# A change to a kernel

A Trainium2 kernel in raw Bass. Each change is traced through the code before it is run; then its result is given, and at the end why.

## The inputs

From the reference program:

~~~python
kernel_name = 'mk_seq_postln_d1_jaxref_r8_d91f28'
~~~

The reference program's inputs, by name, type and shape:

~~~text
L0_attn_x: float32 [8, 512, 256]
L0_attn_w_qkv: float32 [256, 768]
L0_attn_w_out: float32 [256, 256]
L0_ffn_gate_w: float32 [16, 256]
L0_ffn_gate_b: float32 [16]
L0_ffn_w1: float32 [16, 176, 256]
L0_ffn_b1: float32 [16, 176]
L0_ffn_w2: float32 [16, 256, 176]
L0_ffn_b2: float32 [16, 256]
L0_ffn_w3: float32 [16, 176, 256]
L0_ffn_b3: float32 [16, 176]
L0_ffn_ws1: float32 [352, 256]
L0_ffn_bs1: float32 [352]
L0_ffn_ws2: float32 [256, 352]
L0_ffn_bs2: float32 [256]
L0_ffn_ws3: float32 [352, 256]
L0_ffn_bs3: float32 [352]
~~~

## The kernel

This version passes the check below. Parts that the changes do not touch are left out, as marked.

~~~python
from contextlib import ExitStack
import numpy as np
import concourse.bass as bass
from concourse import mybir
P = 128
B, S, D = 8, 512, 256
HEADS, HD = 16, 16
E, H, HS, TOP_K = 16, 176, 352, 6
KD = D // P
QT = S // P
GH = 4
NG = HEADS // GH
# ... lines 13 to 17 left out
FILLS = 11
T_ALL = B * S
PAY = 276
ID_COL = D + E
CAP = T_ALL + P
UNUSED_ROW = E * CAP
BLOCKS = 208
UNROLL = 8
HK = H // 2
UP, W2_AT = 2 * H, 4 * H
W_COLS = W2_AT + 2 * D
W_E = 2 * W_COLS
BIAS_AT, BIAS_K, DOWN_K = 96, 98, 100
ST = 3
HALF = 2
HT_TOK = HALF * P
HALVES = T_ALL // HT_TOK
HC1 = 10
T1 = ST * HC1
T_SH = ST * HALVES
# ... lines 38 to 40 left out
TWO_ONES = float(np.array([0x3F803F80], np.uint32).view(np.float32)[0])
ABOVE_ALL = 3.3e38
PROB_FILLS = [(kt, (2 * pair + i,)) for kt in (0, 1) for pair in range(2) for i in range(2)] + [
# ... lines 44 to 50 stand in the diff
)
FILLS_OF_SUB = [
    [2, 1, 2, 2, 0, 2, 0, 2],
# ... lines 54 to 94 left out
QK = NEXT_BATCH[:4]
# ... lines 96 to 110 left out
EPILOGUE_AT = {2: ("t0", "t1"), 4: ("p0", "p1"), 6: ("x0", "x1"), 8: ("r",), 10: ("d",)}
NORMALIZE_TILE, SOFTMAX_TILE, STORE_X1_TILE, RANK_TILE = 5, 9, 8, 10
SCATTERS_UP_TO_INVERSE = 9
# ... lines 114 to 122 stand in the diff
SPLIT_FIRST_X1_AT = (3, 4)
CLEARED, CONSTS = 10, 15
GAP, GAP2 = 352, 3160
# ... lines 126 to 130 left out
def has(b, g, stage):
    first, last = isinstance(b, int) and b == 0, isinstance(b, int) and b == B - 1
# ... lines 133 to 138 left out
def fill_no(b, key):
    if isinstance(b, int) and b == 0:
        return fill_of(len(PROLOGUE) + MISC_FIRST.index(key) + 1)
    keys = list(MISC)
    if isinstance(b, int) and b == B - 1:
# ... lines 144 to 148 left out
assert len(MISC) % 2 == 0
def epilogue_fill(stage):
    return fill_of(FILLS_BEFORE_EPILOGUE + EPILOGUE.index(stage) + 1)
def postln_layer(nc, xT, x, wqk, wv, wo, gw, gb, ws, we, b13, b2s, out):
    fp32, f32r, bf16 = mybir.dt.float32, mybir.dt.float32r, mybir.dt.bfloat16
    i32, u32 = mybir.dt.int32, mybir.dt.uint32
# ... lines 155 to 161 stand in the diff
        return where.enter_context(nc.sbuf_tensor(name, shape, dt))
    def sa(name, shape, dt=fp32):
        return sb(name, shape, dt, phase_a)
    with ctx:
        x1_d = nc.dram_tensor("x1_d", (T_ALL + P, D), fp32).ap()
        z_d = nc.dram_tensor("z_d", (T_ALL + P, D), fp32).ap()
# ... lines 168 to 175 left out
        bias = sb("bias13", [P, 2, ST])
        b2_rows = sb("b2_rows", [P, D])
        select = sb("select", [P, P], f32r)
        row_mask = sb("row_mask", [P, 1])
# ... lines 180 to 184 left out
        combine = sb("combine", [P, UNROLL])
        tokens = sb("tokens", [P, UNROLL], u32)
# ... lines 187 to 198 left out
        values = [sa(f"values{n}", [P, QT, HEADS, 32]) for n in range(2)]
# ... lines 200 to 226 left out
        before = sa("before", [P, P], bf16)
# ... lines 228 to 248 left out
        index = [sa(f"index{n}", [P, QT * TOP_K], u32) for n in range(2)]
        raw0 = probs[0][:].rearrange("p h t -> p (h t)")
        wqk_raw, wv_raw, wo_raw = raw0[:, 0:1024], raw0[:, 1024:1536], raw0[:, 1536:2048]
        phase_a.close()
        w_raw = [sb(f"w_raw{n}", [P, W_COLS], where=phase_w) for n in range(2)]
        phase_w.close()
        xb_hi = [sb(f"xb_hi{n}", [P, KD, P], f32r) for n in range(2)]
        xb_lo = [sb(f"xb_lo{n}", [P, KD, P], f32r) for n in range(2)]
        hb = [sb(f"hb{n}", [P, H]) for n in range(2)]
# ... lines 258 to 263 stand in the diff
        X1T = [sb(f"x1T_{n}", [P, 2, KD, HT_TOK], f32r) for n in range(2)]
        w_shared = sb("ws_hi_lo", [P, ST, 2, 6, P], f32r)
        W = [w_shared[:, :, n] for n in range(2)]
        z_sb = [sb(f"z_sb{n}", [P, HALF, D], where=phase_z) for n in range(2)]
        x1T_raw = [sb(f"x1T_raw{n}", [P, KD, HT_TOK], where=phase_z) for n in range(2)]
        phase_z.close()
        y_sb = [sb(f"y_sb{n}", [P, D]) for n in range(4)]
        xb = [sb(f"xb{n}", [P, PAY]) for n in range(4)]
        w_all = sb("we_hi_lo", [P, E, 2, W_COLS], f32r, phase_b)
        w_flat = w_all[:].rearrange("p e n c -> p (e n c)")
        phase_b.close()
# ... lines 275 to 278 left out
        fin_mv = sb("fin_mv", [P, HALVES, HALF, 2])
        fin_var = sb("fin_var", [P, HALVES, HALF])
        fin_rstd = sb("fin_rstd", [P, HALVES, HALF])
# ... lines 282 to 288 stand in the diff
        PROLOGUE_BANKS = [psum[:, n, :] for n in (0, 1, 2, 3, 6, 7)]
        uv_ps = [psum[:, n, :] for n in range(2)]
        y_ps = [psum[:, 4 + n, :] for n in range(2)]
        xt_ps = [psum[:, n, :] for n in (2, 6)]
        ht_ps = [psum[:, n, :] for n in (3, 7)]
        tables_ps = psum[:, 3, :]
# ... lines 295 to 313 left out
        sm_free = sem("sm_free")
# ... lines 315 to 332 left out
        index_done = sem("index_done")
        scattered = [sem(f"scattered{n}") for n in range(2)]
        table_step = sem("table_step")
        pad_rows_done = sem("pad_rows_done")
        pad_stored = sem("pad_stored")
        blocks_full = sem("blocks_full")
        blocks_done = sem("blocks_done")
        tables_loaded = sem("tables_loaded")
# ... lines 341 to 344 left out
        small_loaded = sem("small_loaded")
        z_set = sem("z_set")
        wt_hi = sem("wt_hi")
# ... lines 348 to 353 stand in the diff
        uv_tile_full = sem("uv_tile_full")
        gated_done = sem("gated_done")
        hidden_done = sem("hidden_done")
        h_hi_done = sem("h_hi_done")
        h_lo_done = sem("h_lo_done")
        down_done = sem("down_done")
# ... lines 360 to 372 left out
        hb_ones = sem("hb_ones")
# ... lines 374 to 392 left out
        SCATTERS = QT * TOP_K
# ... lines 394 to 403 left out
        def split_x1_of(T):
            return T // ST + 1 if T % ST == 1 and T // ST + 1 < HALVES else None
        def tokens_of(rows, t):
            return rows[t * S:t * S + S].rearrange("(q p) d -> p q d", p=P)
        def settle(eng, passed):
            eng.sem_inc(passed, 1)
# ... lines 410 to 418 stand in the diff
            sp.dma_start(wqk_raw, wqk).then_inc(wqk_loaded, 16)
            sp.dma_start(xT_raw[:], xT[0]).then_inc(xT_loaded, 16)
            sp.dma_start(wv_raw, wv).then_inc(w_loaded, 16)
# ... lines 422 to 424 left out
            def load_stack(nb, par, n):
                dst, blocks = ((stack_q[par], Q_BLOCKS), (stack_k[par], K_BLOCKS))[n]
                bank, count = fill_no(nb - 1, key_of(QK[2 * n + 1]))
                for part, (ready, value) in enumerate(((misc_free[bank], count), (part_m_done, 4 * nb + 2 * n + 2),
# ... lines 429 to 439 left out
            def iteration(b, par):
                last = isinstance(b, int) and b == LAST
                first = isinstance(b, int) and b == 0
# ... lines 443 to 476 left out
            def load_w(i):
                if i >= 2:
                    sp.wait_ge(wt_lo, i - 1)
                if i < ST:
                    sp.dma_start(w_raw[i % 2][:, 0:6 * P], ws[i]).then_inc(wt_loaded[i % 2], 16)
                else:
                    sp.dma_start(w_raw[i % 2][:], we[W_ORDER[i - ST]]).then_inc(wt_loaded[i % 2], 16)
# ... lines 484 to 496 left out
            def store_pads():
                sp.wait_ge(pad_rows_done, 1)
                for e in range(0, E, 4):
# ... lines 500 to 502 left out
                    for r in rows:
                        sp.dma_start(xs_d[bass.ds(r, P), :], pad_block[:]).then_inc(pad_stored, 16)
            def load_tables():
                sp.wait_ge(blocks_done, 1)
                for q in range(4):
                    sp.dma_start(tables[0:1, q, :], table_rows[q:q + 1, :]).then_inc(tables_loaded, 16)
            def shared_tiles():
                for i in range(8, W_ON_SP):
# ... lines 511 to 516 stand in the diff
                    rows += nc.values_load_multi_w_load_instructions(
                        table[0:1, bass.ds(j0 + q, 4)], engines=[mybir.EngineType.SP], min_val=0,
                        max_val=UNUSED_ROW, skip_runtime_bounds_check_because="clamped to the unused row")[1]
                if first:
                    sp.wait_ge(pad_stored, 16 * (E + 1))
                    for n in range(2):
# ... lines 523 to 528 stand in the diff
                    sp.dma_start(xb[k % 4][:], xs_d[bass.ds(rows[k], P), :]).then_inc(xb_loaded[k % 4], 16)
            def load_final(i):
                rows = slice(i * HT_TOK, i * HT_TOK + HT_TOK)
                for dst, src in ((fin_x, x1_d), (fin_z, z_d)):
                    sp.dma_start(dst[i][:], src[rows].rearrange("(q p) d -> p q d", p=P)).then_inc(fin_loaded[i], 16)
# ... lines 534 to 541 left out
            for n, (dst, blocks) in enumerate(((stack_q[0], Q_BLOCKS), (stack_k[0], K_BLOCKS))):
                for bank in range(2):
                    sp.wait_ge(misc_free[bank], n + 1)
# ... lines 545 to 555 left out
            late = T_ALL + P - HC1 * HT_TOK
            sp.dma_start(z_d[HC1 * HT_TOK:T_ALL + P].rearrange("(q p) d -> p q d", p=P),
                         b2_rows[:].unsqueeze(1).to_broadcast([P, late // P, D])).then_inc(z_set, 16)
            sp.dma_start(x1_d[T_ALL:T_ALL + P], b2_rows[:]).then_inc(z_set, 16)
            sp.wait_ge(cleared, CLEARED)
            sp.wait_ge(consts, CONSTS)
            sp.dma_start(xs_d[UNUSED_ROW:UNUSED_ROW + P, :], pad_block[:]).then_inc(pad_stored, 16)
# ... lines 563 to 565 left out
            sp.wait_ge(tables_loaded, 64)
            by_blocks(sp, load_blocks)
            sp.wait_ge(y_full, BLOCKS)
            for hc in range(HC1 + 2, HALVES):
                load_x1T(hc)
            for n in range(2):
                sp.wait_ge(added[n], 16 * (BLOCKS // 2))
# ... lines 573 to 578 left out
        def _(pe):
            def fill(no, banks=shared):
                bank, count = no
                pe.wait_ge(misc_free[bank], count - 1)
                return banks[bank], misc_full[bank]
            def three_pass(dst, lhs, rhs):
                n = 0
                for k in range(KD):
                    for a, b in PARTS3:
                        last = nc.tensor.matmul(dst, lhs(a, k), rhs(b, k), start=n == 0, stop=n == 3 * KD - 1)
                        n += 1
# ... lines 590 to 598 stand in the diff
                    head = GH * g + h
                    dst = sm[bank][:, i * width:(i + 1) * width]
                    nc.tensor.matmul(dst, stack_q[par][0:STACK, head, qt * P:qt * P + P],
                                     stack_k[par][0:STACK, head, 0:width], start=True, stop=False)
                    last = nc.tensor.matmul(dst[:, width - P:width], ident_bf[:], causal[:], start=False, stop=True)
                last.then_inc(sm_full, 1)
            def scores(G, par, g, s):
                for f in PROB_FILLS_OF_SUB[s]:
                    kt, heads = PROB_FILLS[f]
                    n = SF * G + f
                    if not (isinstance(n, int) and n < ST_BANKS):
                        pe.wait_ge(exp_done, n - (ST_BANKS - 1))
                    width = S - kt * P
                    for i, h in enumerate(heads):
                        head = GH * g + h
                        last = nc.tensor.matmul(st[f % ST_BANKS][:, i * width:(i + 1) * width],
# ... lines 615 to 618 left out
            def attend(G, par, g, kt):
                if kt == 0 and not (isinstance(G, int) and G == 0):
                    pe.wait_ge(rows_used, G)
                pe.wait_ge(mask_done, 4 * G + (kt + 1))
                for j in range(GH):
                    last = nc.tensor.matmul(ov[32 * j:32 * j + 32, kt * P:S], values[par][:, kt, GH * g + j, :],
# ... lines 625 to 638 left out
            def transpose_max(misc, full, G, gpar):
                pe.wait_ge(sm_free, FILLS * G + FILLS)
# ... lines 641 to 647 left out
            def transpose_rows(misc, full, src, k):
                for qt in range(QT):
                    last = nc.tensor.transpose(misc[:, qt * P:qt * P + P], src[:, qt, k * P:k * P + P], ident[:])
# ... lines 651 to 681 left out
            def misc_stage(b, g, stage, bank, tp=0):
                misc, full = bank
# ... lines 684 to 703 left out
            def iteration(b, par):
                whole = isinstance(b, int)
# ... lines 706 to 737 left out
            for G in range(2):
                for f in range(FILLS):
                    scores_for_max(G, 0, G, f)
                    if (G, f) == (1, 1):
                        for bank in range(2):
                            pe.wait_ge(misc_free[bank], 3)
# ... lines 744 to 756 left out
            def shared_up(T):
                t, hc, n = T % ST, T // ST, T % 2
                if T < ST:
                    pe.wait_ge(wt_lo, t + 1)
                if t == 0:
                    pe.wait_ge(x1T_lo_done, hc + 1)
                if T in (T1, T1 + 1):
                    pe.wait_ge(hb_done, BLOCKS - 1 + T - T1)
                elif T >= 2:
                    pe.wait_ge(hidden_done, T - 1)
                src = X1T[hc % 2]
                for i in range(2):
                    last = three_pass(uv_ps[n][:, i * HT_TOK:(i + 1) * HT_TOK], lambda a, k: W[a][:, t, 2 * i + k, :],
                                      lambda b, k: src[:, b, k, :])
                last.then_inc(uv_tile_full, 1)
            def shared_down(T):
                t, hc, n = T % ST, T // ST, T % 2
                pe.wait_ge(h_lo_done, T + 1)
                if t == 0 and hc in (HC1, HC1 + 1):
                    pe.wait_ge(y_out, BLOCKS - 1 + hc - HC1)
                elif t == 0 and hc >= 2:
                    pe.wait_ge(z_done, hc - 1)
                for j in range(HALF):
                    for m, (a, b) in enumerate(PARTS3):
                        last = nc.tensor.matmul(
                            y_ps[hc % 2][:, j * D:j * D + D], (h_hi, h_lo)[a][n][:, j * P:j * P + P],
                            W[b][:, t, 4:6, :].rearrange("p d n -> p (d n)"),
                            start=t == 0 and j == 0 and m == 0, stop=t == ST - 1 and m == 2, skip_group_check=True)
                last.then_inc(down_done, 1)
# ... lines 786 to 797 left out
            def block_up(j0, k, at, first):
# ... lines 799 to 802 left out
                nc.tensor.matmul(uv, select[0:BIAS_K, :], w_flat[0:BIAS_K, bass.ds(at + W_COLS + W2_AT, UP)],
                                 start=True, stop=False)
                for d in range(KD):
                    for a, b in PARTS3:
                        last = nc.tensor.matmul(uv, (xb_hi, xb_lo)[a][k % 2][:, d, :],
                                                w_flat[:, bass.ds(at + b * W_COLS + d * UP, UP)], start=False,
# ... lines 809 to 818 left out
            def block_down(j0, k, at, early):
# ... lines 820 to 826 left out
                for d in range(KD):
                    for a, b in PARTS3:
                        rows = DOWN_K if (d, a, b) == (KD - 1, 0, 1) else HK
                        last = nc.tensor.matmul(y, (hb_hi, hb_lo)[a][k % 2][0:rows, d, :],
                                                w_flat[0:rows, bass.ds(at + b * W_COLS + W2_AT + d * D, D)],
# ... lines 832 to 834 left out
            def blocks(j0, first, last):
                ats = [] if first else [nc.snap(r, min_val=0, max_val=W_E * (E - 1)) for r in two_before]
                for q in range(0, UNROLL, 4):
                    ats += nc.values_load_multi_w_load_instructions(
                        offsets[0:1, bass.ds(j0 + q, 4)], engines=[mybir.EngineType.PE], min_val=0,
                        max_val=W_E * (E - 1), skip_runtime_bounds_check_because="an expert's number times a size")[1]
# ... lines 841 to 846 stand in the diff
                    if not (last and k >= UNROLL - 2):
                        x_rows(*moved(j0, k + 2))
                    if not (first and k < 2):
                        block_down(*moved(j0, k - 2), ats[k - 2] if k >= 2 else earlier[k], first)
                for r, at in zip(two_before, ats[UNROLL - 2:]):
                    nc.regs_mov(r, at)
            pe.wait_ge(exp_done, SF * NG * B)
            for T in range(T1):
# ... lines 855 to 859 left out
                    block_tables()
            shared_down(T1 - 2)
            shared_down(T1 - 1)
# ... lines 863 to 869 stand in the diff
            earlier = [nc.snap(r, min_val=0, max_val=W_E * (E - 1)) for r in two_before]
            end = BLOCKS - UNROLL
            shared_up(T1)
            block_hT(end, UNROLL - 1, False)
            block_down(end, UNROLL - 2, earlier[0], False)
            shared_up(T1 + 1)
            block_down(end, UNROLL - 1, earlier[1], False)
            for T in range(T1 + 2, T_SH):
# ... lines 878 to 882 left out
        def _(act):
            def copy(dst, src, scale=1.0):
                return nc.scalar.activation(dst, src, ACT.Copy, scale=scale)
            def probabilities(G, fills):
                for f in fills:
                    kt, heads = PROB_FILLS[f]
                    n, width = len(heads), S - kt * P
                    act.wait_ge(st_full, SF * G + (f + 1))
                    if not (isinstance(G, int) and G == 0):
                        act.wait_ge(pv_done, 4 * G + (kt - 3))
                    nc.scalar.activation(probs[kt][:, heads[0]:heads[0] + n, :],
                                         st[f % ST_BANKS][:, 0:n * width].rearrange("p (h t) -> p h t", h=n),
                                         ACT.Exp).then_inc(exp_done, 1)
            def split_w(i):
                e = W_ORDER[i - ST] if i >= ST else None
                if e == AFTER_SCORES:
                    act.wait_ge(st_full, SF * NG * B)
                if e == AFTER_ATTEND:
                    act.wait_ge(pv_done, 4 * NG * B)
# ... lines 902 to 916 stand in the diff
                else:
                    if i == ST:
                        act.wait_ge(mask_set, 3)
                    copy(w_all[:, e, 0, 0:W2_AT], w_raw[i % 2][:, 0:W2_AT])
                    copy(w_all[:, e, 0, W2_AT:W_COLS], w_raw[i % 2][:, W2_AT:W_COLS], row_mask[:, 0:1]).then_inc(
                        wt_hi, 1)
            def split_x(nb):
                act.wait_ge(xT_loaded, 16 * (nb + 1))
                copy(XT[0][:], xT_raw[:]).then_inc(xT_hi_done, 1)
            def transposed(misc, k):
                copy(t_hi[:, k, :], misc)
                return copy(t_raw[:, k, :], misc)
            def misc_stage(b, g, stage, no, misc=None):
# ... lines 930 to 932 left out
                bank, count = no
                act.wait_ge(misc_full[bank], count)
                if misc is None:
                    misc = shared[bank]
                if stage in QK:
# ... lines 938 to 940 left out
                    if tile == 0 and not (isinstance(b, int) and b == -1):
                        act.wait_ge(stack_loaded, 192 * (b + 1))
                    if not (isinstance(m, int) and m < 2):
                        act.wait_ge(part_l_done, m - 1)
                    copy(parts[tile // 2][0][:, tile % 2, :], misc, scale)
                    copy(rest[:, tile % 2, :], misc, scale).then_inc(misc_free[bank], 1)
                elif stage[0] == "v":
                    f = int(stage[1])
                    dst = values[(b + 1) % 2 if isinstance(b, int) else g][:, 2 * f:2 * f + 2, :, 0:HD]
                    copy(dst, misc.rearrange("p (q h d) -> p q h d", q=2, h=HEADS)).then_inc(misc_free[bank], 1)
                elif stage == "m":
                    G = 4 * b + (g + 1)
                    if not (isinstance(G, int) and G == 0):
                        act.wait_ge(shift_step, 3 * G)
                    if not (isinstance(G, int) and G < 2):
                        act.wait_ge(shift_loaded, 48 * (G - 1))
                    copy(shift_parts[(g + 1) % 2][0][:], misc[0:E, 0:P], -1.0)
                    copy(shift[:], misc[0:E, 0:P], -1.0).then_inc(misc_free[bank], 1)
                elif stage[0] == "t":
# ... lines 960 to 962 left out
                    transposed(misc, k).then_inc(misc_free[bank], 1)
                elif stage[0] == "x":
                    k = int(stage[1])
                    act.wait_ge(t_lo_done, 4 * t + (k + 1))
                    transposed(misc, k).then_inc(misc_free[bank], 1)
            def middle_part(nb, tile):
                act.wait_ge(rest_done, 4 * nb + (tile + 1))
                copy(parts[tile // 2][1][:, tile % 2, :], rest[:, tile % 2, :]).then_inc(part_m_done, 1)
            def read_attn(G):
                act.wait_ge(pv_done, 4 * G + 4)
                if not (isinstance(G, int) and G == 0):
                    act.wait_ge(recip_done, G)
                copy(attn_T[:], ov).then_inc(attn_T_done, 1)
# ... lines 976 to 978 left out
            def split_x1(hc):
                src, loaded, value = raw_x1T(hc)
                act.wait_ge(loaded, value)
                if hc >= 2 and hc != HC1 + 1:
                    act.wait_ge(uv_tile_full, ST * (hc - 1))
                copy(X1T[hc % 2][:, 0], src[:]).then_inc(x1T_hi_done, 1)
            def iteration(b, par):
                whole = isinstance(b, int)
                for g in range(NG):
                    G = 4 * b + g
                    for s in range(SUBS):
# ... lines 990 to 1001 left out
                        if whole and b == LAST and (g, s) in FIRST_W_AT:
                            split_w(FIRST_W_AT[g, s])
# ... lines 1004 to 1007 left out
            copy(WQK[0][:].rearrange("p k t m -> p (k t m)"), wqk_raw).then_inc(w_hi_done, 1)
            split_x(0)
            act.wait_ge(w_loaded, 32)
            copy(WV[0][:].rearrange("p k n -> p (k n)"), wv_raw).then_inc(w_hi_done, 1)
            copy(WO[0][:].rearrange("p k n -> p (k n)"), wo_raw).then_inc(w_hi_done, 1)
            act.wait_ge(gw_loaded, 32)
            copy(GW[:, :, 0:E], gw_raw[:]).then_inc(w_hi_done, 1)
# ... lines 1015 to 1027 left out
            def silu(T):
# ... lines 1029 to 1032 left out
                nc.scalar.activation(hidden[n][:], uv_ps[n][:, 0:HT_TOK], ACT.Silu,
                                     bias=bias[:, 0, T % ST:T % ST + 1]).then_inc(gated_done, 1)
            def high(T):
                act.wait_ge(hidden_done, T + 1)
                if T >= 2:
                    act.wait_ge(down_done, T - 1)
                copy(h_hi[T % 2][:], hidden[T % 2][:]).then_inc(h_hi_done, 1)
            def high_x(j0, k, early):
# ... lines 1041 to 1043 left out
                copy(xb_hi[k % 2][:], xt_ps[k % 2][:, 0:D].rearrange("p (d t) -> p d t", d=KD)).then_inc(x_hi_done, 1)
            def high_h(j0, k, early):
# ... lines 1046 to 1050 left out
                copy(hb_hi[k % 2][0:HK], ht_ps[k % 2][0:HK, 0:D].rearrange("p (d t) -> p d t", d=KD)).then_inc(
# ... lines 1052 to 1057 left out
            def weigh(j0, k, early):
# ... lines 1059 to 1061 left out
                    act.wait_ge(added[k % 2], 8 * j0 + 16 * (k // 2 - 1))
                elif k == 0:
                    for n in range(2):
# ... lines 1065 to 1070 stand in the diff
                        high_h(*moved(j0, k - 2), first)
                    if not (first and k < 3):
                        weigh(*moved(j0, k - 3), first)
# ... lines 1074 to 1079 stand in the diff
                for q in range(HALF):
                    last = nc.scalar.activation(fin_x[i][:, q, :], fin_x[i][:, q, :], ACT.Identity,
                                                bias=fin_shift[:, m, q:q + 1], scale=fin_rstd[:, m, q:q + 1])
                last.then_inc(fin_done, 1)
            act.wait_ge(small_loaded, 32)
            def load_x1T(hc):
# ... lines 1086 to 1088 left out
                if hc == HC1 + 1:
                    act.wait_ge(uv_tile_full, T1)
                act.dma_start(buf[:], x1T_of(hc)).then_inc(loaded, 16)
            def load_w(i):
                act.wait_ge(wt_lo, i - 1)
                act.dma_start(w_raw[i % 2][:], we[W_ORDER[i - ST]]).then_inc(wt_loaded[i % 2], 16)
# ... lines 1095 to 1102 left out
            for T in range(T1):
# ... lines 1104 to 1108 left out
                if T % ST == ST - 1 and T // ST + 3 < HC1 + 1:
                    load_x1T(T // ST + 3)
# ... lines 1111 to 1114 left out
                if T in W_ITEM_AT:
                    split_w(W_ITEM_AT[T])
                if T in W_LOAD_AT:
                    load_w(W_LOAD_AT[T])
                epilogue(T)
                if T >= 6 and T % ST == 0:
                    store_z((T - 6) // ST)
                if T == T1 - 1:
                    load_x1T(HC1 + 1)
                if T == STORE_X1_TILE:
# ... lines 1125 to 1139 stand in the diff
            silu(T1 + 1)
            high(T1)
            split_x1(HC1 + 1)
            weigh(end, UNROLL - 1, False)
            for T in range(T1 + 2, T_SH):
# ... lines 1145 to 1154 left out
        def _(dve):
            def split_w(i):
                dve.wait_ge(wt_hi, i + 1)
                if i < ST:
                    nc.vector.tensor_tensor(W[1][:, i],
                                            w_raw[i % 2][:, 0:6 * P].rearrange("p (s n) -> p s n", s=6),
                                            W[0][:, i].bitcast(fp32), ALU.subtract).then_inc(wt_lo, 1)
                else:
                    e = W_ORDER[i - ST]
                    nc.vector.tensor_tensor(w_all[:, e, 1, :], w_raw[i % 2][:], w_all[:, e, 0, :].bitcast(fp32),
                                            ALU.subtract).then_inc(wt_lo, 1)
            def low_x1(hc):
                src = raw_x1T(hc)[0]
                dve.wait_ge(x1T_hi_done, hc + 1)
                nc.vector.tensor_tensor(X1T[hc % 2][:, 1], src[:], X1T[hc % 2][:, 0].bitcast(fp32),
                                        ALU.subtract).then_inc(x1T_lo_done, 1)
            def maxima(G, g, f, gpar):
# ... lines 1172 to 1178 stand in the diff
                for qt in (2 * f, 2 * f + 1):
                    last = nc.vector.bn_stats(stats[:, qt, :], src[:, qt, 0:D])
                last.then_inc(step, 1)
# ... lines 1182 to 1186 left out
            def normalize(buf, done, tiles=range(QT)):
                for qt in tiles:
                    last = nc.vector.tensor_scalar(buf[:, qt, 0:D], buf[:, qt, 0:D], mean_var[:, qt, 0:1],
                                                   rstd[:, qt:qt + 1], ALU.subtract, ALU.mult)
                last.then_inc(done, 1)
            def misc_stage(b, tp, stage, no):
                t = b - 1
                if stage[0] == "p":
                    f = int(stage[1])
                    bank, count = no
                    dve.wait_ge(misc_full[bank], count)
                    if f == 0:
                        dve.wait_ge(xres_loaded, 16 * (t + 1))
                        if not (isinstance(t, int) and t < 2):
                            dve.wait_ge(scattered[tp], (t - tp) * (8 * SCATTERS))
                    nc.vector.tensor_tensor(x1p[tp][:, 2 * f:2 * f + 2, 0:D],
                                            banks_of(b)[bank].rearrange("p (q d) -> p q d", q=2),
                                            x_res[:, 2 * f:2 * f + 2, :], ALU.add).then_inc(misc_free[bank], 1)
# ... lines 1205 to 1207 left out
            def banks_of(b):
                return shared_late if isinstance(b, int) and b == B else shared
            def rest_of(nb, tile, no):
                dve.wait_ge(misc_free[no[0]], no[1])
                nc.vector.tensor_tensor(rest[:, tile % 2, :], rest[:, tile % 2, :],
                                        parts[tile // 2][0][:, tile % 2, :], ALU.subtract).then_inc(rest_done, 1)
            def low_x_of(nb):
                dve.wait_ge(xT_hi_done, nb + 1)
                nc.vector.tensor_tensor(XT[1][:], xT_raw[:], XT[0][:].bitcast(fp32), ALU.subtract).then_inc(
                    xT_lo_done, 1)
            def split_shift(G, gpar, no, step):
                high, mid, low = shift_parts[gpar]
                if step == 0:
                    dve.wait_ge(misc_free[no[0]], no[1])
                    nc.vector.tensor_tensor(shift_rest[:], shift[:], high[:], ALU.subtract).then_inc(shift_step, 1)
# ... lines 1223 to 1225 left out
                else:
                    dve.wait_ge(shift_step, 3 * G + 2)
                    nc.vector.tensor_tensor(low[:], shift_rest[:], mid[:], ALU.subtract).then_inc(shift_step, 1)
# ... lines 1229 to 1239 left out
            def route(t, tp, no, part):
# ... lines 1241 to 1248 left out
                elif part == 1:
# ... lines 1250 to 1252 left out
                    nc.vector.tensor_tensor(logits[:], logits[:], top[:].unsqueeze(2).to_broadcast([P, QT, E]),
                                            ALU.subtract).then_inc(router_step, 1)
# ... lines 1255 to 1272 left out
                else:
# ... lines 1274 to 1279 left out
                    if not (isinstance(t, int) and t < 2):
# ... lines 1281 to 1286 left out
            def rank(t, tp, no):
                bank, count = no
                full = banks_of(t + 1)[bank]
                dve.wait_ge(misc_full[bank], count)
# ... lines 1291 to 1293 left out
                nc.vector.tensor_tensor(carry[:], full[:, QT * E:QT * E + E], carry[:], ALU.add).then_inc(
                    misc_free[bank], 1)
# ... lines 1296 to 1302 left out
                nc.vector.tensor_scalar(index[tp][:].rearrange("p (q k) -> p q k", q=QT), top_place[:, :, 0:TOP_K],
                                        1.0, None, ALU.subtract).then_inc(index_done, 1)
            def expert_rows(no):
                dve.wait_ge(misc_free[no[0]], no[1])
                nc.vector.tensor_scalar(pad_rows[:], carry[0:1, :], 1.0, None, ALU.subtract).then_inc(pad_rows_done, 1)
                nc.vector.tensor_tensor(full_steps[:], carry[:].unsqueeze(2).to_broadcast([P, E, T_ALL // P]), step[:],
# ... lines 1309 to 1335 left out
            def block_tables():
                dve.wait_ge(blocks_full, 1)
                nc.vector.tensor_copy(table_rows[:], tables_ps[0:4, 0:P])
                nc.vector.tensor_copy(block_e[:], tables_ps[:, P:3 * P]).then_inc(blocks_done, 1)
            def iteration(b, par):
                whole = isinstance(b, int)
                for g in range(NG):
                    G = 4 * b + g
                    for s in range(SUBS):
# ... lines 1345 to 1372 left out
                        if whole and b == LAST and (g, s) in FIRST_W_AT:
                            split_w(FIRST_W_AT[g, s])
# ... lines 1375 to 1422 left out
            for n, ((hi, lo), raw, names) in enumerate(
# ... lines 1424 to 1426 left out
                nc.vector.tensor_tensor(lo[:].rearrange(names), raw, hi[:].bitcast(fp32).rearrange(names),
                                        ALU.subtract).then_inc(w_lo_done, 1)
                if n == 0:
                    dve.wait_ge(xT_hi_done, 1)
                    nc.vector.tensor_tensor(XT[1][:], xT_raw[:], XT[0][:].bitcast(fp32), ALU.subtract).then_inc(
                        xT_lo_done, 1)
            dve.wait_ge(w_hi_done, 4)
            nc.vector.tensor_tensor(GW[:, :, E:2 * E], gw_raw[:], GW[:, :, 0:E].bitcast(fp32),
                                    ALU.subtract).then_inc(w_lo_done, 1)
# ... lines 1436 to 1442 left out
            nc.vector.tensor_tensor(row_mask[:], scan_ones[:, 0:1], ident[:, BIAS_AT + 1:BIAS_AT + 2],
                                    ALU.subtract).then_inc(mask_set, 1)
            dve.wait_ge(mask_set, 2)
            nc.vector.tensor_tensor(row_mask[:], row_mask[:], ident[:, BIAS_AT + 3:BIAS_AT + 4],
                                    ALU.subtract).then_inc(mask_set, 1)
            ones(1)
            for G in range(2):
                for f in range(FILLS):
# ... lines 1451 to 1455 left out
            def hide(T):
                n = T % 2
                dve.wait_ge(gated_done, T + 1)
                nc.vector.scalar_tensor_tensor(hidden[n][:], uv_ps[n][:, HT_TOK:2 * HT_TOK],
                                               bias[:, 1, T % ST:T % ST + 1], hidden[n][:], ALU.add,
                                               ALU.mult).then_inc(hidden_done, 1)
            def low(T):
                dve.wait_ge(h_hi_done, T + 1)
                nc.vector.tensor_tensor(h_lo[T % 2][:], hidden[T % 2][:], h_hi[T % 2][:].bitcast(fp32),
                                        ALU.subtract).then_inc(h_lo_done, 1)
            def shared_out(hc):
                dve.wait_ge(down_done, ST * (hc + 1))
# ... lines 1468 to 1471 left out
            def low_x(j0, k, early):
                dve.wait_ge(x_hi_done, j0 + (k + 1))
                nc.vector.tensor_tensor(xb_lo[k % 2][:], xt_ps[k % 2][:, 0:D].rearrange("p (d t) -> p d t", d=KD),
                                        xb_hi[k % 2][:].bitcast(fp32), ALU.subtract).then_inc(x_lo_done, 1)
            def low_h(j0, k):
                dve.wait_ge(hb_hi_done, j0 + (k + 1))
                nc.vector.tensor_tensor(hb_lo[k % 2][0:HK], ht_ps[k % 2][0:HK, 0:D].rearrange("p (d t) -> p d t", d=KD),
                                        hb_hi[k % 2][0:HK].bitcast(fp32), ALU.subtract).then_inc(hb_lo_done, 1)
# ... lines 1480 to 1483 left out
                nc.vector.tensor_copy(tokens[:, k:k + 1], xb[k % 4][:, ID_COL:ID_COL + 1].bitcast(u32)).then_inc(
                    xb_used, 1)
            def block_hide(j0, k):
# ... lines 1487 to 1492 stand in the diff
                        low_h(*moved(j0, k - 2))
                    if not (last and k == UNROLL - 1):
# ... lines 1495 to 1500 stand in the diff
                if i >= HC1:
                    dve.wait_ge(down_done, ST * (i + 1))
                    nc.vector.tensor_tensor(fin_x[i][:], y_ps[i % 2].rearrange("p (q d) -> p q d", q=HALF), fin_x[i][:],
# ... lines 1504 to 1513 left out
                if m % 2:
                    two = slice(m - 1, m + 1)
# ... lines 1516 to 1518 left out
            def final_shift(k):
                two = slice(2 * k, 2 * k + 2)
# ... lines 1521 to 1523 left out
            def low_t(stage):
                no, k = epilogue_fill(stage), int(stage[1])
                dve.wait_ge(misc_free[no[0]], no[1])
                nc.vector.tensor_tensor(t_lo[:, k, :], t_raw[:, k, :], t_hi[:, k, :].bitcast(fp32),
                                        ALU.subtract).then_inc(t_lo_done, 1)
            for T in range(T1):
# ... lines 1530 to 1537 left out
                if T in W_ITEM_AT:
                    split_w(W_ITEM_AT[T])
                if T >= 5 and (T - 5) % ST == 0:
                    shared_out((T - 5) // ST)
# ... lines 1542 to 1549 stand in the diff
            end = BLOCKS - UNROLL
            low_h(end, UNROLL - 2)
            hide(T1)
            low_h(end, UNROLL - 1)
            hide(T1 + 1)
            low(T1)
            low_x1(HC1 + 1)
            for T in range(T1 + 2, FINAL_FROM + HALVES):
# ... lines 1558 to 1570 left out
        def _(pool):
# ... lines 1572 to 1577 left out
            def split_x(nb):
                pool.wait_ge(xT_hi_done, nb + 1)
                nc.gpsimd.tensor_tensor(XT[1][:], xT_raw[:], XT[0][:].bitcast(fp32), ALU.subtract).then_inc(
                    xT_lo_done, 1)
            def misc_stage(b, g, stage, no):
                t = b - 1
                if stage[0] in "tx":
                    k = int(stage[1])
                    pool.wait_ge(misc_free[no[0]], no[1])
                    nc.gpsimd.tensor_tensor(t_lo[:, k, :], t_raw[:, k, :], t_hi[:, k, :].bitcast(fp32),
                                            ALU.subtract).then_inc(t_lo_done, 1)
            def last_part(nb, tile):
                part, half = parts[tile // 2], tile % 2
                pool.wait_ge(part_m_done, 4 * nb + (tile + 1))
                nc.gpsimd.tensor_tensor(part[2][:, half, :], rest[:, half, :], part[1][:, half, :],
                                        ALU.subtract).then_inc(part_l_done, 1)
            def inverse_std(ready, step, c):
                tiles = slice(0, QT)
# ... lines 1596 to 1602 left out
            def iteration(b, par):
                whole = isinstance(b, int)
# ... lines 1605 to 1621 left out
            def scatter(t, tp, n):
                if n == 0:
                    pool.wait_ge(index_done, t + 1)
                    settle(pool, passed_pool)
                nc.gpsimd.indirect_dma_start(
                    out=xs_d[:, :], out_offset=bass.IndirectOffsetOnAxis(ap=index[tp][:, n:n + 1], axis=0),
                    in_=x1p[tp][:, n // TOP_K, :], in_offset=None).then_inc(scattered[tp], 16)
# ... lines 1629 to 1632 left out
            for n in range(2):
                nc.gpsimd.memset(values[n][:, :, :, HD:32], 0.0).then_inc(cleared, 1)
# ... lines 1635 to 1644 left out
            for n in range(2):
                nc.gpsimd.memset(values[n][:, :, :, HD:HD + 1], 1.0).then_inc(consts, 1)
            nc.gpsimd.affine_select(out=before[:], in_=before[:], pattern=[[1, P]], compare_op=ALU.is_gt, fill=0.0,
                                    base=0, channel_multiplier=-1).then_inc(consts, 1)
            nc.gpsimd.iota(pad_block[:, ID_COL:ID_COL + 1].bitcast(i32), pattern=[[1, 1]], base=T_ALL,
# ... lines 1650 to 1655 left out
            nc.gpsimd.iota(step[:], pattern=[[CAP, E], [P, T_ALL // P]], base=1, channel_multiplier=0,
# ... lines 1657 to 1665 left out
                iteration(b, b % 2)
            def low(T):
                pool.wait_ge(h_hi_done, T + 1)
# ... lines 1669 to 1675 stand in the diff
                for n in range(2):
                    ones_at = hb_hi[n][BIAS_AT:P, KD - 1, :]
                    nc.gpsimd.affine_select(out=ones_at, in_=ones_at.bitcast(fp32), pattern=[[0, P]],
# ... lines 1679 to 1694 left out
            def blocks(j0, first, last):
                for k in range(UNROLL):
# ... lines 1697 to 1701 left out
            for n in range(SCATTERS):
# ... lines 1703 to 1705 left out
            for n in range(SCATTERS):
# ... lines 1707 to 1709 left out
            def final_inverse(k):
                two = slice(2 * k, 2 * k + 2)
# ... lines 1712 to 1727 left out
def laid_out(i):
# ... lines 1729 to 1733 left out
    ws = np.zeros((ST, P, 6, P), np.float32)
    b13 = np.zeros((P, 2, ST), np.float32)
    padded = np.zeros((ST * P, D), np.float32)
    for n, (w, bias) in enumerate((("L0_ffn_ws1", "L0_ffn_bs1"), ("L0_ffn_ws3", "L0_ffn_bs3"))):
        padded[0:HS] = f[w]
        ws[:, :, 2 * n:2 * n + 2, :] = padded.reshape(ST, P, KD, P).transpose(0, 3, 2, 1)
        column = np.zeros(ST * P, np.float32)
        column[0:HS] = f[bias]
        b13[:, n, :] = column.reshape(ST, P).T
    padded[0:HS] = f["L0_ffn_ws2"].T
    ws[:, :, 4:6, :] = padded.reshape(ST, P, KD, P)
    we = np.zeros((E, P, W_COLS), np.float32)
    for n, name in enumerate(("L0_ffn_w1", "L0_ffn_w3")):
        w = f[name].transpose(0, 2, 1).reshape(E, KD, P, H)
        for k in range(KD):
            we[:, :, k * UP + n * H:k * UP + n * H + H] = w[:, k]
    w2 = f["L0_ffn_w2"].transpose(0, 2, 1).reshape(E, KD, HK, D)
    for k in range(KD):
        we[:, 0:HK, W2_AT + k * D:W2_AT + k * D + D] = w2[:, k]
    for row in range(2):
        we[:, BIAS_AT + row, W2_AT:W2_AT + H] = f["L0_ffn_b1"]
        we[:, BIAS_AT + row, W2_AT + H:W2_AT + UP] = f["L0_ffn_b3"]
        we[:, BIAS_AT + 2 + row, W2_AT + D:W_COLS] = f["L0_ffn_b2"]
    return {
# ... lines 1758 to 1765 left out
        "we": we,
# ... lines 1767 to 1782 left out
~~~

## The check

Each version is built for the chip and then run in the instruction-level simulator with its race detector on. The run must end, and the outputs must be finite and agree with the reference within bounds. A version can fail by a data race, a semaphore race, a deadlock, NaN or inf, wrong values, a read of memory that it has not written, or a refusal by the build. The simulator fills memory that was never written with NaN and refuses most reads of bytes that still belong to an earlier tile. The race detector takes semaphore waits and drains, with what follows from them, as order. Queue order serves between TensorE's matmuls and transposes, except in the row-tile case below; on another engine it does not order a compute instruction's write after an earlier compute instruction's read, whatever the distance. It also counts as data races, when nothing orders them, two engines on one PSUM bank and 32-partition quadrant, reads included; two matmuls from different row tiles of one tiling mode into one bank and quadrant; and two Pool instructions in which different Q7 cores both read or both write the same 16 partitions, the cores being counted from each operand's start partition. A wait on an engine's compute instruction covers its earlier compute instructions. Most reads of SBUF or PSUM bytes last written under another tensor's name are refused, padding included.

## Change 1, to the kernel above

~~~diff
--- before.py
+++ after.py
@@ -44,7 +44,7 @@
     (kt, (2 * pair, 2 * pair + 1)) for kt in (2, 3) for pair in range(2)]
 PROB_FILLS_OF_SUB = [(0, 1), (2, 3), (4, 5), (6, 7), (8,), (9,), (10,), (11,)]
 SF = len(PROB_FILLS)
-ST_BANKS = 3
+ST_BANKS, SM_BANKS = 2, 3
 assert SF % ST_BANKS == 0
 SCORE_FILLS = (
     [(3, (h,)) for h in range(4)] + [(2, (h,)) for h in range(4)] + [(1, (0, 1)), (1, (2, 3)), (0, (0, 1, 2, 3))]
@@ -114,9 +114,15 @@
 TABLE_TILES = (11, 12, 14)
 W_ITEMS = ST + E
 W_ORDER = (0, 1, 14, 2, 3, 4, 5, 6, 7, 8, 9, 10, 11, 12, 13, 15)
-W_ITEM_AT = {2: 6, 3: 7, 4: 8, 6: 9, 8: 10, 11: 11, 12: 12, 14: 13, 16: 14, 17: 15, 19: 16, 22: 17}
-W_LOAD_AT = {12: 13, 13: 14, 15: 15, 17: 16, 18: 17, 20: 18}
-W_IN_TILES, W_ON_SP = max(W_ITEM_AT.values()) + 1, min(W_LOAD_AT.values())
+W_ITEM_AT = {2: 6, 4: 7, 6: 8, 9: 9, 12: 10, 14: 11, 16: 12, 18: 13, 20: 14}
+W_LOAD_AT = {13: 12, 15: 13, 17: 14}
+W_FRONT, W_ON_SP = max(W_ITEM_AT.values()) + 1, min(W_LOAD_AT.values())
+LATE_W = W_ITEMS - W_FRONT
+LATE_TURNS = 2
+LATE_W_AT = {4 * m + 2 + half: (m, half) for m in range(LATE_W) for half in range(2)}
+LATE_LOAD_AT = {4 * m + 3: m for m in range(LATE_W)}
+LATE_CHECK = 4
+assert all((e - (E - TOP_K)) * T_ALL >= P * UNROLL * (LATE_TURNS + 1) for e in W_ORDER[W_FRONT - ST:])
 AFTER_SCORES, AFTER_ATTEND, AFTER_ROUTER, AFTER_RANK, AFTER_TABLES, AFTER_SCATTER = 2, 5, 9, 12, 13, 15
 FINAL_ORDER = (10, 0, 1, 11, 2, 3, 12, 4, 5, 13, 6, 7, 14, 8, 9, 15)
 FINAL_FROM = DVE_LOW_UP_TO = T1 + 6
@@ -155,7 +161,7 @@
     ALU, ACT, AX = mybir.AluOpType, mybir.ActivationFunctionType, mybir.AxisListType
     ctx = ExitStack()
     phase_a = ExitStack()
-    phase_b, phase_w, phase_z = ExitStack(), ExitStack(), ExitStack()
+    phase_b, phase_w, phase_z, phase_l = ExitStack(), ExitStack(), ExitStack(), ExitStack()
     def sem(name):
         return ctx.enter_context(nc.semaphore(name))
     def sb(name, shape, dt=fp32, where=ctx):
@@ -258,6 +264,8 @@
         hb_hi = [sb(f"hb_hi{n}", [P, KD, P], f32r) for n in range(2)]
         hb_lo = [sb(f"hb_lo{n}", [P, KD, P], f32r) for n in range(2)]
         sb("raw_end", [P, 2 * W_COLS - 4 * KD * P * 2 - 2 * H])
+        late_raw = sb("late_raw", [P, W_COLS], where=phase_l)
+        phase_l.close()
         hidden = [sb(f"hidden{n}", [P, HT_TOK]) for n in range(2)]
         h_hi = [sb(f"h_hi{n}", [P, HT_TOK], f32r) for n in range(2)]
         h_lo = [sb(f"h_lo{n}", [P, HT_TOK], f32r) for n in range(2)]
@@ -282,7 +290,7 @@
         fin_shift = sb("fin_shift", [P, HALVES, HALF])
         psum = ctx.enter_context(nc.psum_tensor("psum", [P, 8, S], fp32))
         st = [psum[:, n, :] for n in range(ST_BANKS)]
-        sm = [psum[:, 4 + n, :] for n in range(2)]
+        sm = [psum[:, n, :] for n in (2, 4, 5)]
         ov = psum[:, 6, :]
         shared = [psum[:, n, :] for n in (3, 7)]
         shared_late = [psum[:, n, :] for n in (6, 7)]
@@ -348,6 +356,9 @@
         mask_set = sem("mask_set")
         wt_lo = sem("wt_lo")
         x1T_loaded = [sem(f"x1T_loaded{n}") for n in range(2)]
+        late_w_loaded = sem("late_w_loaded")
+        late_w_hi = sem("late_w_hi")
+        late_w_lo = sem("late_w_lo")
         x1T_hi_done = sem("x1T_hi_done")
         x1T_lo_done = sem("x1T_lo_done")
         late_loaded = [sem(f"late_loaded{n}") for n in range(len(x1T_late))]
@@ -410,9 +421,10 @@
         def moved(j0, k):
             return j0 + (k // UNROLL) * UNROLL, k % UNROLL
         def by_blocks(eng, body):
-            body(0, True, False)
-            with eng.Fori(0, BLOCKS // UNROLL - 2) as turn:
-                body(UNROLL * turn + UNROLL, False, False)
+            for turn in range(LATE_TURNS):
+                body(UNROLL * turn, turn == 0, False)
+            with eng.Fori(0, BLOCKS // UNROLL - LATE_TURNS - 1) as turn:
+                body(UNROLL * turn + LATE_TURNS * UNROLL, False, False)
             body(BLOCKS - UNROLL, False, True)
         @block.sync
         def _(sp):
@@ -511,6 +523,12 @@
                     load_w(i)
                 store_pads()
                 load_tables()
+            def load_late_w(m):
+                if m == 0:
+                    sp.wait_ge(down_done, T1)
+                else:
+                    sp.wait_ge(late_w_lo, 2 * m)
+                sp.dma_start(late_raw[:], we[W_ORDER[W_FRONT - ST + m]]).then_inc(late_w_loaded, 16)
             def load_blocks(j0, first, last):
                 rows = []
                 for q in range(0, UNROLL, 4):
@@ -523,6 +541,8 @@
                         sp.wait_ge(scattered[n], 16 * SCATTERS * (B // 2))
                     sp.wait_ge(x1T_lo_done, HC1 + 1)
                 for k in range(UNROLL):
+                    if isinstance(j0, int) and j0 + k in LATE_LOAD_AT:
+                        load_late_w(LATE_LOAD_AT[j0 + k])
                     if not (first and k < 4):
                         sp.wait_ge(xt_full, j0 + (k - 3))
                         sp.wait_ge(xb_used, j0 + (k - 3))
@@ -590,9 +610,9 @@
                 return last
             def scores_for_max(G, par, g, f):
                 n = FILLS * G + f
-                bank = (g + f) % 2
-                if not (isinstance(n, int) and n < 2):
-                    pe.wait_ge(sm_free, n - 1)
+                bank = n % SM_BANKS
+                if n >= SM_BANKS:
+                    pe.wait_ge(sm_free, n - (SM_BANKS - 1))
                 qt, heads = SCORE_FILLS[f]
                 width = P * (qt + 1)
                 for i, h in enumerate(heads):
@@ -841,6 +861,8 @@
                 if not first:
                     earlier, ats = ats[:2], ats[2:]
                 for k in range(UNROLL):
+                    if not isinstance(j0, int) and k == LATE_CHECK:
+                        pe.wait_ge(late_w_lo, 2 * LATE_W)
                     block_up(j0, k, ats[k], first)
                     if not (first and k < 1):
                         block_hT(*moved(j0, k - 1), first)
@@ -863,7 +885,7 @@
             offsets = tables[:, 2:4, :].rearrange("o q j -> o (q j)")
             two_before = [nc.alloc_registers(f"two_before{n}", engines=[mybir.EngineType.PE]) for n in range(2)]
             pe.wait_ge(tables_loaded, 64)
-            pe.wait_ge(wt_lo, W_ITEMS)
+            pe.wait_ge(wt_lo, W_FRONT)
             for k in range(2):
                 x_rows(0, k)
             by_blocks(pe, blocks)
@@ -902,15 +924,6 @@
                 if e == AFTER_ROUTER:
                     act.wait_ge(router_step, STEPS_R * B)
                     act.wait_ge(x1_stored, STORED * (B + 1))
-                if e == AFTER_RANK:
-                    act.wait_ge(index_done, B)
-                if e == AFTER_TABLES:
-                    act.wait_ge(blocks_done, 1)
-                    act.wait_ge(pad_stored, 16 * (E + 1))
-                    act.wait_ge(tables_loaded, 64)
-                if e == AFTER_SCATTER:
-                    for n in range(2):
-                        act.wait_ge(scattered[n], 16 * SCATTERS * (B // 2))
                 act.wait_ge(wt_loaded[i % 2], 16 * (i // 2 + 1))
                 if i < ST:
                     copy(W[0][:, i], w_raw[i % 2][:, 0:6 * P].rearrange("p (s n) -> p s n", s=6)).then_inc(wt_hi, 1)
@@ -1065,6 +1078,23 @@
                         act.wait_ge(z_stored[n], 16 * (HC1 // 2))
                 nc.scalar.activation(y_sb[k % 4][:], y_ps[k % 2][:, 0:D], ACT.Copy,
                                      scale=combine[:, k:k + 1]).then_inc(y_out, 1)
+            def split_late_w(m, half):
+                e = W_ORDER[W_FRONT - ST + m]
+                if half == 0:
+                    if e == AFTER_RANK:
+                        act.wait_ge(index_done, B)
+                    if e == AFTER_TABLES:
+                        act.wait_ge(blocks_done, 1)
+                        act.wait_ge(pad_stored, 16 * (E + 1))
+                        act.wait_ge(tables_loaded, 64)
+                    if e == AFTER_SCATTER:
+                        for n in range(2):
+                            act.wait_ge(scattered[n], 16 * SCATTERS * (B // 2))
+                    act.wait_ge(late_w_loaded, 16 * (m + 1))
+                    copy(w_all[:, e, 0, 0:W2_AT], late_raw[:, 0:W2_AT]).then_inc(late_w_hi, 1)
+                else:
+                    copy(w_all[:, e, 0, W2_AT:W_COLS], late_raw[:, W2_AT:W_COLS], row_mask[:, 0:1]).then_inc(
+                        late_w_hi, 1)
             def blocks(j0, first, last):
                 for k in range(UNROLL):
                     if not (first and k < 2):
@@ -1074,6 +1104,8 @@
                     if not (last and k == UNROLL - 1):
                         high_x(*moved(j0, k + 1), first)
                     block_silu(j0, k, first)
+                    if isinstance(j0, int) and j0 + k in LATE_W_AT:
+                        split_late_w(*LATE_W_AT[j0 + k])
             def normalized(m):
                 i = FINAL_ORDER[m]
                 act.wait_ge(fin_shift_done, m // 2 + 1)
@@ -1125,15 +1157,14 @@
                     store_x1(LAST, LAST % 2)
             high(T1 - 1)
             store_z(HC1 - 2)
-            for i in range(W_IN_TILES, W_ITEMS):
-                split_w(i)
             store_z(HC1 - 1)
-            act.wait_ge(wt_lo, W_ITEMS)
+            act.wait_ge(wt_lo, W_FRONT)
             high_x(0, 0, True)
             by_blocks(act, blocks)
             end = BLOCKS - UNROLL
             high_h(end, UNROLL - 2, False)
             weigh(end, UNROLL - 3, False)
+            act.wait_ge(late_w_lo, 2 * LATE_W)
             silu(T1)
             high_h(end, UNROLL - 1, False)
             weigh(end, UNROLL - 2, False)
@@ -1172,7 +1203,7 @@
                 qt, heads = SCORE_FILLS[f]
                 width, n = P * (qt + 1), len(heads)
                 dve.wait_ge(sm_full, FILLS * G + (f + 1))
-                src = sm[(g + f) % 2][:, 0:n * width].rearrange("p (h k) -> p h k", h=n)
+                src = sm[(FILLS * G + f) % SM_BANKS][:, 0:n * width].rearrange("p (h k) -> p h k", h=n)
                 nc.vector.reduce_max(rowmax[gpar][:, heads[0]:heads[0] + n, qt], src, AX.X).then_inc(
                     sm_free, 1)
             def layer_norm_stats(src, f, step, base):
@@ -1487,6 +1518,12 @@
                 dve.wait_ge(silu_done, j0 + (k + 1))
                 nc.vector.tensor_tensor(hb[k % 2][:], uv_ps[k % 2][:, H:2 * H], hb[k % 2][:], ALU.mult).then_inc(
                     hb_done, 1)
+            def split_late_w(m, half):
+                e = W_ORDER[W_FRONT - ST + m]
+                cols = slice(W2_AT * half, W_COLS if half else W2_AT)
+                dve.wait_ge(late_w_hi, 2 * m + half + 1)
+                nc.vector.tensor_tensor(w_all[:, e, 1, cols], late_raw[:, cols], w_all[:, e, 0, cols].bitcast(fp32),
+                                        ALU.subtract).then_inc(late_w_lo, 1)
             def blocks(j0, first, last):
                 for k in range(UNROLL):
                     if not (first and k < 2):
@@ -1495,6 +1532,8 @@
                         low_x(*moved(j0, k + 1), first)
                         weights_of(*moved(j0, k + 1))
                     block_hide(j0, k)
+                    if isinstance(j0, int) and j0 + k in LATE_W_AT:
+                        split_late_w(*LATE_W_AT[j0 + k])
             def final_stats(m):
                 i = FINAL_ORDER[m]
                 dve.wait_ge(fin_sum, m + 1)
@@ -1542,8 +1581,6 @@
                 epilogue(T)
             low(T1 - 1)
             shared_out(HC1 - 1)
-            for i in range(W_IN_TILES, W_ITEMS):
-                split_w(i)
             low_x(0, 0, True)
             weights_of(0, 0)
             by_blocks(dve, blocks)
@@ -1669,7 +1706,9 @@
                 nc.gpsimd.tensor_tensor(h_lo[T % 2][:], hidden[T % 2][:], h_hi[T % 2][:].bitcast(fp32),
                                         ALU.subtract).then_inc(h_lo_done, 1)
             def bias_rows():
-                pool.wait_ge(wt_lo, W_ITEMS)
+                pool.wait_ge(wt_lo, W_FRONT)
+                for n in range(2):
+                    pool.wait_ge(scattered[n], 16 * SCATTERS * (B // 2))
                 for n in range(2):
                     nc.gpsimd.memset(hb_hi[n][P // 2:P, KD - 1, :].bitcast(fp32), 0.0).then_inc(cleared, 1)
                 pool.wait_ge(cleared, CLEARED + 2)
~~~

### Trace

1. The diff in order.
 - `ST_BANKS, SM_BANKS = 2, 3`: two banks in the `st` ring, three in the `sm` ring.
 - `W_ITEM_AT`, `W_LOAD_AT`: items 6..14 in tiles, ACT loads 12..14, `W_FRONT`=15, `W_ON_SP`=12, `LATE_W`=4, plus the maps and an assertion.
 - `phase_l`, `late_raw`: a 4864-byte buffer that overlays `hidden`, `h_hi` and `h_lo`.
 - `sm` at banks 2, 4, 5; three new `late_w_*` semaphores.
 - `by_blocks`: two static turns, then a shorter loop.
 - SP: `load_late_w`. PE: ring index and wait, `LATE_CHECK`, `W_FRONT`. ACT: waits moved from `split_w` to `split_late_w`, and a wait before `silu(T1)`. DVE: ring index, `split_late_w`. Pool: `bias_rows` waits.

2. `st` ring. Fill n waits `exp_done >= n-1`: n=2 waits 1 (fill 0 read), n=3 waits 2. SF=12 is divisible by 2, so `f % ST_BANKS` continues across groups: fill 12 uses bank 0 after fill 10's exp, fill 13 bank 1 after fill 11's. Can the tighter ring close a cycle with `pv_done`? ACT's order of `probabilities` inside a sub is left out. The printed waits make an exp depend on `attend` of group G-1 only, and no printed line places that attend behind the waiting fill.

3. `sm` ring. n = 11G+f, bank n%3, wait `sm_free >= n-2`: n=3 waits 1, n=4 waits 2, n=11 (G=1, f=0) uses bank 2 and waits 9, which covers n=8, its predecessor on that bank. DVE reads `sm[(FILLS * G + f) % SM_BANKS]`, the same index. The list index needs an integer n. The batch loops of PE and DVE are left out; Pool's printed `iteration(b, b % 2)` indexes lists with its second argument, which suits an unrolled loop.

4. Bank 2 is also `PROLOGUE_BANKS[2]`. Can the first score fill, which has no wait, meet ACT's read of that prologue fill? The scores read `stack_q` and `stack_k`. Before its stack DMAs, SP runs `sp.wait_ge(misc_free[bank], n + 1)`; for n=1 both banks' counts reach 2, so fills 0..3, banks 0, 1, 2 and 3, have been read. PE's own wait on the stack load is left out, but its operands come from that load. `st` no longer names bank 2. At the other end, `x_rows` writes bank 2 after `wt_lo >= 15`, a DVE increment later than every maximum. This closes on the `misc_free` wait.

5. Tile-phase items. SP loads 8..11; `load_w(11)` waits `wt_lo` 10, item 9 at T=9. ACT loads 12 at T=13 (waits 11, item 10 at T=12), 13 at T=15 (waits 12, item 11 at T=14), 14 at T=17 (waits 13, item 12 at T=16). Splits at 16, 18 and 20 come later. Each load on a parity semaphore follows the previous user's split, so no two are in flight. `e == AFTER_ROUTER` is item 13, still in `split_w`. The guarded experts 12, 13 and 15 are items 16..18, all late, and their waits moved with them.

6. Do early block writes need the removed ACT waits? `xb_hi` through `hb_lo` overlay `w_raw`, last read by item 14. ACT waits `wt_lo` 15 before `high_x(0,0)`, PE and Pool wait 15 too, and DVE's `low_x` follows `x_hi_done`. `y_sb` is 4096 bytes, exactly over `z_sb`, guarded by `z_stored`. `xb` is written by SP after `pad_stored`, `scattered` and `x1T_lo_done`. `ht_ps[0]`, bank 3, is written after PE's `tables_loaded` wait, hence after DVE's read of `tables_ps`.

7. `late_raw`: W_COLS = 704+512 = 1216, 4864 bytes, from the end of `raw_end`. `hidden` takes 2048, `h_hi` 2048 and `h_lo[0]` 1024, so it ends inside `h_lo[0]` and never reaches `X1T`. The first DMA waits `down_done` 30. PE's last down matmul waited `h_lo_done` 30, which follows all reads of `hidden`, and its completion covers the reads of `h_hi` and `h_lo`. The buffer is closed and overlaid, so space does not grow.

8. Late schedule. SP loads m before blocks 3, 7, 11, 15; ACT and DVE split at blocks 2/3, 6/7, 10/11, 14/15. Load 0 needs only `down_done`. Load 1 waits `late_w_lo` 2, from DVE block 3, with `xb` 0..6 already issued; block 3 needs at most row block 5. Load 3 waits 6, from DVE block 11; row blocks up to 14 are already issued and `x_rows` at block 11 needs 13. ACT at block 14 then sees `late_w_loaded` 64, and PE reads row block 15 at block 13, after load 3 on SP. No cycle. One late DMA is in flight at a time, so waits of 16, 32, 48 and 64 are unambiguous, as the Trainium skill's page "DMA: Bandwidth & Descriptors" asks when it warns against two in-flight DMAs on one semaphore.

9. Split operands. ACT writes columns 0:704, then 704:1216 with `row_mask`; DVE waits `late_w_hi` 2m+half+1 and subtracts the same columns. All operands are SBUF tensors starting at partition 0. `late_w_lo` ends at 8.

10. Does PE reach a late expert too early? Each token picks 6 distinct experts of 16, so at least e-10 of its picks are below e. For e=11 at least 4096 rows, 32 blocks, come first. The first loop turn starts at block 16, and `LATE_CHECK` waits 8 at block 20, before block 32. The check repeats each turn with a settled value. ACT and DVE finish the splits at block 15 without needing block 20. Ascending expert order is computed in omitted lines; the assertion assumes it.

11. `by_blocks`: bodies at 0, 8, then 16+8·turn for 23 turns, last 192, then 200: 26 bodies. At j0=8, k=0, `moved` gives (0,5) for `weigh` and its wait is `added` 16, the value the loop's first turn formed before. `two_before` is set in body 0 and read by body 8.

12. Reuse of `late_raw` at the end: ACT waits `late_w_lo` 8 before `silu(T1)` writes `hidden[0]`. DVE's last read is covered; ACT's own reads precede DVE's through `late_w_hi`. `hide`, `high` and `low` follow through `gated_done` and `h_hi_done`. Each tensor is fully rewritten before it is read under its own name.

13. Pool: `bias_rows` now waits for all scatters. Could it precede them on Pool's queue? The call is left out, but the former `wt_lo >= W_ITEMS` already depended on ACT's `scattered` wait, so that placement would have hung before. The wait adds no cycle.

14. Weighing: no fault follows from the printed lines. What remains is the two-bank `st` ring against ACT's omitted order, and integer batch indices. The riskiest new access is the late DMA over `hidden` and `h_hi`, closed by `sp.wait_ge(down_done, T1)` at one end and `act.wait_ge(late_w_lo, 2 * LATE_W)` at the other. The forecast is a pass.

Verdict before the run: it passes the check (chance of passing: 82 in 100).

### Result

The version passed the check. It also gave the right result on a Trainium2 chip.

## Why change 1 passed

A near version failed with a data race:

~~~text
RaceCondition: Serialization hazard (Pool instruction with Q7 core 6 reading SBUF partitions 96-111 then Pool instruction with Q7 core 0 reading SBUF partitions 96-111): the earlier instruction completes at semaphore $141 >= 1536 and engine Pool has only waited for $141 >= 1152 when the current instruction issues; two Q7 cores both reading, or both writing, the same 16 SBUF partitions at the same time can corrupt data and hang the Pool engine (seen on trn2 hardware). Make the Pool engine wait for the earlier instruction's completion before it issues the current one.
Earlier instruction:
[cut]
~~~

From that version to this one:

~~~diff
--- before.py
+++ after.py
@@ -121,5 +121,5 @@
 LATE_TURNS = 2
 LATE_W_AT = {4 * m + 2 + half: (m, half) for m in range(LATE_W) for half in range(2)}
-LATE_LOAD_AT = {4 * m + 4: m for m in range(LATE_W)}
+LATE_LOAD_AT = {4 * m + 3: m for m in range(LATE_W)}
 LATE_CHECK = 4
 assert all((e - (E - TOP_K)) * T_ALL >= P * UNROLL * (LATE_TURNS + 1) for e in W_ORDER[W_FRONT - ST:])
@@ -1709,4 +1709,6 @@
                 pool.wait_ge(wt_lo, W_FRONT)
                 for n in range(2):
+                    pool.wait_ge(scattered[n], 16 * SCATTERS * (B // 2))
+                for n in range(2):
                     nc.gpsimd.memset(hb_hi[n][P // 2:P, KD - 1, :].bitcast(fp32), 0.0).then_inc(cleared, 1)
                 pool.wait_ge(cleared, CLEARED + 2)
~~~

The weakest place is Pool's `bias_rows`. It reads `hb_hi[n][BIAS_AT:P, KD - 1, :]` with `affine_select`, an operand starting at partition 96, so core 0 takes partitions 96-111. A Pool instruction on an operand starting at 0 uses core 6 there.

The message puts the earlier instruction's completion at 1536 = 16 * 24 * 4, which is `16 * SCATTERS * (B // 2)`: all scatters of one parity. Pool had waited only for 1152, one batch of 384 short. The pair is cut; likely it is a last-batch `indirect_dma_start` reading `index[tp]`, then that `affine_select`.

The old kernel was protected transitively: `pool.wait_ge(wt_lo, W_ITEMS)` needed expert 15's split, and ACT waited for `scattered` at `e == AFTER_SCATTER` before it. The change makes that split late, so `wt_lo >= W_FRONT` no longer implies the scatters are complete. The added `pool.wait_ge(scattered[n], 16 * SCATTERS * (B // 2))` restores that order directly. The near version lacks it and raced.

The deciding rule is in the message and in the stated check: two Q7 cores must not both read, or both write, the same 16 partitions without a wait for the earlier completion. Pool queue order does not supply that wait.

The trace in hindsight. The forecast was right. Step 13 came closest: it found the old dependence of `wt_lo >= W_ITEMS` on ACT's `scattered` wait, but tested it only for a deadlock and never asked what race the new wait prevents. Step 14 likewise named the late DMA as the riskiest access, not the Pool reads. Steps 2, 3 and 4 rested partly on left-out ACT, PE and DVE loops, step 10 on the omitted expert order and step 13 on the omitted call of `bias_rows`. The pass settles the doubts about the two-bank `st` ring and the integer batch indices.

To carry over. When a change lowers a count that one engine waits for, list everything the old count implied through other engines' waits, including completion of Pool's own scatters before a Pool instruction whose operand starts at another partition.
